# Macaron block: Mamba mixer, spectral attention and two mixture-of-experts feed-forward layers

A Trainium2 kernel in raw Bass, and a series of changes to it. Each change is traced through the code, then its result is given.

The kernel runs segments `i` from -1 to 9 as a software pipeline: one segment interleaves up to four feed-forward calls with the Mamba mixer of one sequence and the attention of another. `segment_steps` builds one list of steps and `number` gives each step its index and semaphore counts; ACT, DVE, PE and Pool each walk that list and run their share of it, while SP reads from it which kinds of step the segment holds. A layer normalization is split into `ln_a` (statistics on DVE, then `var_eps` and `rstd` on Pool), `ln_b` (scaling on DVE) and `ln_c` (PE, ACT and DVE). `stats` and `var_eps` are single buffers, `moments`, `rstd` and `xn` have two slots, and `val`, `act_hi` and `act_lo` are rings of three. Semaphores order the engines inside a segment, and between segments each engine drains and `meet_all` clears the counts.

## The inputs

The reference program's inputs, by name, type and shape:

~~~text
L0_attn_x: float32 [8, 512, 128]
L0_attn_W_in: float32 [512, 128]
L0_attn_conv_w: float32 [256, 4]
L0_attn_conv_b: float32 [256]
L0_attn_W_xproj: float32 [40, 256]
L0_attn_W_dt: float32 [256, 8]
L0_attn_b_dt: float32 [256]
L0_attn_A_log: float32 [256, 16]
L0_attn_D_skip: float32 [256]
L0_attn_W_out: float32 [128, 256]
L0_ffn_Wr: float32 [128, 8]
L0_ffn_W1: float32 [8, 128, 192]
L0_ffn_W2: float32 [8, 192, 128]
L0_ffn_W3: float32 [8, 128, 192]
L1_attn_Wq: float32 [128, 128]
L1_attn_bq: float32 [128]
L1_attn_Wk: float32 [128, 128]
L1_attn_bk: float32 [128]
L1_attn_Wv: float32 [128, 128]
L1_attn_bv: float32 [128]
L1_ffn_router_w: float32 [8, 128]
L1_ffn_experts_bias: float32 [8]
L1_ffn_w1: float32 [8, 128, 256]
L1_ffn_w3: float32 [8, 128, 256]
L1_ffn_w2: float32 [8, 256, 128]
L1_ffn_sw1: float32 [1, 128, 256]
L1_ffn_sw3: float32 [1, 128, 256]
L1_ffn_sw2: float32 [1, 256, 128]
~~~

## The kernel

This version passes the check below. Parts that the changes do not touch are left out, as marked.

~~~python
import concourse.bass as bass
from concourse import mybir
from contextlib import ExitStack
import numpy as np
BATCH, SEQ, DIM = 8, 512, 128
P = 128
TILES = SEQ // P
INNER, HALVES, STATES, TAPS, RANK = 256, 2, 16, 4, 8
EXPERTS = 8
HID0, HID1 = 192, 256
BLOCKS0 = EXPERTS * HID0 // P
BLOCKS1 = (EXPERTS + 1) * HID1 // P
GATES = EXPERTS + 1
PARTS = 3
REAL, IMAG = DIM // 2 + 1, DIM // 2 - 1
LN_EPS, MAG_EPS = 1e-5, 1e-8
COL, _at = {}, 0
for _name, _w in (("r0", EXPERTS), ("r1", EXPERTS), ("up0", BLOCKS0 * P), ("gate0", BLOCKS0 * P),
                  ("down0", BLOCKS0 * P), ("in", 2 * INNER), ("up1", BLOCKS1 * P),
                  ("gate1", BLOCKS1 * P), ("down1", BLOCKS1 * P)):
    COL[_name], _at = _at, _at + _w
SPLIT_COLS = _at
CHUNKS = 8
CHUNK = SPLIT_COLS // CHUNKS
CALLS = {0: dict(layer=0, xin="xb", xout="xc", set=0), 1: dict(layer=1, xin="xe", xout="xe", set=1),
         2: dict(layer=1, xin="xc", xout="xc", set=0), 3: dict(layer=0, xin="xl", xout="xl", set=1)}
MIXER_SET = 2
BLOCKS = (BLOCKS0, BLOCKS1)
HG, RING, LAG = 2, 3, 2
EXP_STATES = 2
MIXER_EXTRA = 2
UNITS = HALVES * STATES
DECAY_RING, SCAN_RING = 8, 5
def selector_at(layer, k):
    if layer == 1:
        return k // 2 * P
    pair, r = divmod(k, 3)
    return (2 * pair * P, 2 * pair * P + P // 2, (2 * pair + 1) * P)[r]
class Step:
    def __init__(self, kind, c=None, k=None, n=None, t=None, b=None, src=None,
                 set=None, layer=None):
        self.kind, self.c, self.k, self.n, self.t, self.b = kind, c, k, n, t, b
        self.src, self.set, self.layer = src, set, layer
        self.x_misc = self.x_mb = 0
def prep_steps(c):
    about = dict(src=CALLS[c]["xin"], set=CALLS[c]["set"], layer=CALLS[c]["layer"])
    return [Step(k, **about) for k in ("ln_a", "ln_b", "ln_c", "rt_a", "rt_b", "rt_c")]
def mamba_steps():
    about = dict(src="xa", set=MIXER_SET)
    m = [Step(k, **about) for k in ("ln_a", "ln_b", "ln_c")] + [Step("m_in")]
    m += [Step("m_conv", t=t) for t in range(TAPS)]
    m += [Step(k) for k in ("m_xp", "m_bc", "m_bc2", "m_dt", "m_sp", "m_sp2", "m_sp3")]
    for n in range(STATES + 2):
        if n % EXP_STATES == 0 and n < STATES:
            m.append(Step("m_exp", n=n))
        m += [Step("m_even", n=n), Step("m_odd", n=n)]
    return m + [Step(k) for k in ("m_z", "m_gate", "m_out")]
def attn_steps():
    about = dict(src="xc", set=MIXER_SET)
    return [Step(k, **about) for k in ("ln_a", "ln_b", "ln_c")] + \
        [Step("a_f", t=t) for t in range(TILES)] + \
        [Step(k) for k in ("a_pow", "a_mag", "a_rec", "a_kv", "a_cum", "a_o", "a_t", "a_i")]
def segment_steps(calls, mamba, attn, next_xa):
    blocks = [(c, k) for c in calls for k in range(BLOCKS[CALLS[c]["layer"]])]
    steps, due = [], []
    mixer = mamba_steps() if mamba else []
    late = (prep_steps(0) if mamba else []) + (attn_steps() if attn else [])
    last = 1 if len(calls) > 1 and 1 in calls else None
    mixer_slots = sum(c != last for c, _ in blocks) + MIXER_EXTRA * (last == 1)
    steps += [Step("x_e")] if calls[0] == 1 else []
    steps += prep_steps(calls[0]) if calls[0] != 0 else []
    chain, opened = [], set()
    def follows(j):
        at = calls.index(blocks[j][0]) + 1
        if at == len(calls) or CALLS[calls[at]]["xin"] == CALLS[blocks[j][0]]["xout"]:
            return None
        return calls[at]
    def step(kind, j):
        c, k = blocks[j]
        return Step(kind, c=c, k=k, b=j)
    def tail(j):
        if j - 2 >= done[0]:
            done[0] = j - 1
            steps.append(step("down", j - 2))
            c, k = blocks[j - 2]
            if k == BLOCKS[CALLS[c]["layer"]] - 1:
                due.append(Step("ye", c=c, b=j - 1))
                due.append(Step("yt", c=c, b=j - 1))
    done = [0]
    for j, (c, k) in enumerate(blocks):
        if due:
            steps.append(due.pop(0))
        if j >= 1 and (j - 1) not in opened:
            steps.append(step("ac", j - 1))
        if ("uh", j) not in opened:
            steps.append(step("uh", j))
        ahead = j + 1 < len(blocks) and (blocks[j + 1][0] == c or follows(j) is not None)
        if ahead:
            if blocks[j + 1][0] != c:
                steps += chain
                chain = []
            steps.append(step("uh", j + 1))
            opened.add(("uh", j + 1))
        steps.append(step("ug", j))
        steps.append(step("cb", j))
        if j >= 1 and (j - 1) not in opened:
            steps.append(step("lo", j - 1))
        tail(j)
        if k == 0:
            chain = prep_steps(follows(j)) if follows(j) is not None else []
        if j == 4 and 1 in calls[1:]:
            steps.append(Step("x_e"))
        if chain and k >= 4:
            steps.append(chain.pop(0))
        if mixer:
            for _ in range(-(-len(mixer) // max(1, mixer_slots - j))):
                steps.append(mixer.pop(0))
        elif c == last and late and k >= 4:
            for _ in range(-(-len(late) // max(1, BLOCKS[CALLS[c]["layer"]] - k))):
                steps.append(late.pop(0))
        if not ahead:
            opened.add(j)
            steps += [step("ac", j), step("lo", j)]
            tail(j + 1)
            tail(j + 2)
            steps += due
            due = []
            if j + 1 < len(blocks):
                steps += prep_steps(blocks[j + 1][0])
    steps += mixer + late
    if next_xa:
        steps.append(Step("x_a"))
    return number(steps, calls)
def lo_on_dve(b):
    return b % 3 == 2
def number(steps, calls):
    misc = mb = mc = 0
    los, lo_at, scaled, x_at, c_at, x_by = [0, 0], {}, {}, {}, {}, {}
    nos = {}
    for s in steps:
        s.misc, s.mb, s.mc = misc, mb, mc
        kind = s.kind
        s.no = nos.get(kind, 0)
        nos[kind] = s.no + 1
        if s.c is not None:
            s.layer, s.set = CALLS[s.c]["layer"], CALLS[s.c]["set"]
            s.nth = calls.index(s.c)
        if kind == "lo":
            by_dve = lo_on_dve(s.b)
            los[by_dve] += 1
            lo_at[s.b] = by_dve, los[by_dve]
        if kind == "down":
            s.lo_dve, s.lo_at = lo_at[s.b]
        if kind == "uh" and s.b >= RING:
            s.lo_dve, s.lo_at = lo_at[s.b - RING]
        if kind == "cb":
            scaled[s.b] = misc + 1
        if kind == "ac":
            s.scaled = scaled[s.b]
        if kind == "ln_a":
            assert nos["ln_a"] - nos.get("ln_c", 0) <= 2
            s.x_misc, s.x_mb = x_by.get(s.src, (0, 0))
        if kind in ("ln_b", "ln_c"):
            assert [t.src for t in steps if t.kind == kind][s.no] == \
                [t.src for t in steps if t.kind == "ln_a"][s.no]
        if kind == "ln_c":
            x_at[s.set] = misc + 1
        if kind == "rt_c":
            c_at[s.set] = misc + 1
        if kind in ("uh", "ug", "rt_a"):
            s.x_at = x_at.get(s.set, 0)
        if kind in ("m_in", "m_z", "a_f"):
            s.x_at = x_at[MIXER_SET]
        if kind == "cb":
            s.c_at = c_at.get(s.set, 0)
        if kind == "x_a":
            s.x_misc, s.x_mb = x_by["xl"]
        if kind == "yt":
            s.xin, s.xout = CALLS[s.c]["xin"], CALLS[s.c]["xout"]
            s.x_misc, s.x_mb = x_by.get(s.xin, (0, 0))
            x_by[s.xout] = (misc + 1, 0)
        if kind in ("m_out", "a_i"):
            s.xin, s.xout = ("xa", "xb") if kind == "m_out" else ("xc", "xc")
            s.x_misc, s.x_mb = x_by.get(s.xin, (0, 0))
            x_by[s.xout] = (0, mb + 1)
        misc += kind in ("ln_c", "rt_a", "rt_c", "cb", "yt")
        mb += kind in ("m_in", "m_z", "m_dt", "m_xp", "m_out", "a_cum", "a_i") or \
            (kind == "m_even" and s.n < STATES) or (kind == "a_f" and s.t % 2 == 0)
        mc += kind in ("m_in", "m_z", "m_dt", "a_t") or \
            (kind == "m_odd" and 1 <= s.n <= STATES) or (kind == "a_f" and s.t % 2 == 1)
    return steps
def macaron_kernel(nc, x_dram, split_dram, proj_dram, xproj_dram, wdt_dram, wout_dram, vec_dram,
                   bias_dram, const_dram, identb_dram, sel_dram, selbc_dram, out_dram):
    f32, r32, bf16, u32 = mybir.dt.float32, mybir.dt.float32r, mybir.dt.bfloat16, mybir.dt.uint32
    ALU, ACT = mybir.AluOpType, mybir.ActivationFunctionType
    ctx = ExitStack()
    with ctx:
        def sb(name, shape, dt=f32):
            return ctx.enter_context(nc.sbuf_tensor(name, shape, dt))
        def bank(name):
            return ctx.enter_context(nc.psum_tensor(name, [P, SEQ], f32))
# ... lines 202 to 219 left out
        X = {n: sb(n, [P, TILES, DIM]) for n in ("xl", "xa", "xb", "xc", "xe")}
# ... lines 221 to 262 left out
        dt_lo = b_sb[0:RANK, 0, :]
        def piece(flat, at, *dims):
            n = int(np.prod(dims))
            ap = flat[:, at:at + n]
            if len(dims) == 2:
                return ap.rearrange("p (a b) -> p a b", a=dims[0])
            return ap.rearrange("p (a b c) -> p a b c", a=dims[0], b=dims[1])
        spec = piece(scan_flat, 0, TILES, 3, DIM)
        kv = piece(scan_flat, 3 * SEQ, TILES, DIM)
# ... lines 272 to 282 left out
        (h_full, g_full, silu_done, act_done, hi_done, lo_done, lo_by_dve, lo_by_pool, down_done, y_copied,
         misc_full, misc_free, mb_full, mb_free, mc_full, mc_free, ln_stats, ln_rstd, ln_xn,
         ln_hi, gap_ready, th_ready, comb_ready, xl_loaded, xe_final, xe_ready, out_stored,
         pad_zeroed, tap_done, u_ready, dtlo_ready, bc_copied, bc_hi, bc_rest_ready, bc_mid_ready,
# ... lines 287 to 289 left out
         pool_chain, arrived) = of_segment = [ctx.enter_context(nc.semaphore(name)) for name in (
            "h_full", "g_full", "silu_done", "act_done", "hi_done", "lo_done", "lo_by_dve", "lo_by_pool", "down_done",
            "y_copied", "misc_full", "misc_free", "mb_full", "mb_free", "mc_full",
            "mc_free", "ln_stats", "ln_rstd", "ln_xn", "ln_hi", "gap_ready", "th_ready",
            "comb_ready", "xl_loaded", "xe_final", "xe_ready", "out_stored", "pad_zeroed", "tap_done",
            "u_ready", "dtlo_ready", "bc_copied", "bc_hi", "bc_rest_ready", "bc_mid_ready", "bc_ready",
# ... lines 296 to 299 left out
        go_sync, go_act, go_dve, go_pe = go = [ctx.enter_context(nc.semaphore(f"go_{e}"))
                                               for e in ("sync", "act", "dve", "pe")]
        w_loaded = [ctx.enter_context(nc.semaphore(f"w_loaded{j}")) for j in range(2)]
        small_loaded = ctx.enter_context(nc.semaphore("small_loaded"))
        block = ctx.enter_context(nc.Block())
        class Count:
            def __init__(self):
                self.n = 0
            def up(self):
                self.n += 1
                return self.n
        def preloaded(i):
            return isinstance(i, int) and i == -1
        def steps_of(i):
            calls = [c for c, on in ((0, 1 <= i <= BATCH), (3, -1 <= i <= BATCH - 2),
                                     (2, 1 <= i <= BATCH), (1, 2 <= i <= BATCH + 1)) if on]
            return segment_steps(calls, 0 <= i < BATCH, 1 <= i <= BATCH, 3 in calls)
        LOOP_FROM, LOOP_TO = 3, BATCH - 1
        def run(e, segment):
            for i in range(-1, LOOP_FROM):
                segment(i, steps_of(i))
            full = steps_of(LOOP_FROM)
            with e.Fori(LOOP_FROM, LOOP_TO) as i:
                segment(i, full)
            for i in range(LOOP_TO, BATCH + 2):
                segment(i, steps_of(i))
# ... lines 326 to 331 left out
        def _(sp):
# ... lines 333 to 344 left out
            def segment(i, steps):
                kinds = {(s.kind, s.c) for s in steps}
                if ("ug", 3) in kinds and not preloaded(i):
                    sp.dma_start(X["xl"][:, :, :],
                                 x_dram[i + 1].rearrange("(t p) d -> p t d", p=P)) \
                        .then_inc(xl_loaded, 16)
                if not isinstance(i, int) or i >= 3:
                    sp.dma_start(out_dram[i - 3].rearrange("(t p) d -> p t d", p=P),
                                 X["xe"][:, :, :]).then_inc(out_stored, 16)
                    sp.wait_ge(out_stored, 16)
                if ("ug", 3) in kinds and not preloaded(i):
                    sp.wait_ge(xl_loaded, 16)
                if isinstance(i, int) and i == BATCH + 1:
# ... lines 358 to 367 left out
        def _(pe):
            def mm3(out, w, x, first, last):
                nc.tensor.matmul(out, w[0], x[0], start=first, stop=False)
                nc.tensor.matmul(out, w[0], x[1], start=False, stop=False)
                return nc.tensor.matmul(out, w[1], x[0], start=False, stop=last)
            def weights(name, k, width=P):
                c = COL[name] + k * width
                return w_hi[:, c:c + width], w_lo[:, c:c + width]
            pe.wait_ge(small_loaded, 16 * len(small))
            pe.wait_ge(bc_copied, 1)
            for j in range(3):
# ... lines 379 to 388 left out
            def segment(i, steps):
                for s in steps:
                    k = s.kind
                    if k in ("ln_c", "rt_a", "rt_c", "cb", "yt"):
                        if k == "ln_c":
                            pe.wait_ge(ln_xn, s.no + 1)
                        if k == "rt_c":
                            pe.wait_ge(comb_ready, s.no + 1)
                        if k == "yt":
                            pe.wait_ge(y_copied, s.nth + 1)
# ... lines 399 to 502 left out
                    elif k == "a_f":
                        if s.x_at > 0:
                            pe.wait_ge(misc_free, s.x_at)
                        ps, full, free, uses = (m_b, mb_full, mb_free, s.mb) if s.t % 2 == 0 \
                            else (m_c, mc_full, mc_free, s.mc)
                        if uses > 0:
                            pe.wait_ge(free, uses)
# ... lines 510 to 512 left out
                    elif k == "a_cum":
# ... lines 514 to 516 left out
                        for t in range(TILES):
                            for v in range(t + 1):
                                ins = nc.tensor.matmul(m_b[:, t * P:(t + 1) * P],
                                                       tri if v == t else ones, kv[:, v, :],
                                                       start=v == 0, stop=v == t)
                        ins.then_inc(mb_full, 1)
# ... lines 523 to 544 left out
        def _(act):
            for j in range(CHUNKS):
                act.wait_ge(w_loaded[j % 2], 16 * (j // 2 + 1))
                nc.scalar.activation(w_hi[:, j * CHUNK:(j + 1) * CHUNK],
                                     staging[:, (j % 2) * CHUNK:(j % 2 + 1) * CHUNK],
                                     ACT.Copy).then_inc(hi_done, 1)
            act.wait_ge(small_loaded, 16 * len(small))
            nc.scalar.activation(a_neg[:, :, :], a_log, ACT.Exp).then_inc(act_chain, 1)
            act.wait_ge(mb_full, 1)
# ... lines 554 to 559 left out
            def segment(i, steps):
                for s in steps:
# ... lines 562 to 566 left out
                    elif k == "rt_a":
                        act.wait_ge(gap_ready, s.no + 1)
                        nc.scalar.activation(th[:, :], gap[:, :], ACT.Tanh, scale=0.5) \
                            .then_inc(th_ready, 1)
# ... lines 571 to 574 left out
                    elif k == "uh":
                        act.wait_ge(h_full, s.b + 1)
                        if s.b >= RING:
                            if s.lo_dve:
                                act.wait_ge(lo_by_dve, s.lo_at)
                            else:
                                act.wait_ge(lo_by_pool, s.lo_at)
                        nc.scalar.activation(val[:, s.b % RING, :], h_ps[s.b % HG][:, :], ACT.Silu) \
# ... lines 583 to 593 left out
                    elif k in ("m_in", "m_z", "m_dt"):
                        for h, (ps, full, free, uses) in enumerate(((m_b, mb_full, mb_free, s.mb),
                                                                    (m_c, mc_full, mc_free, s.mc))):
                            act.wait_ge(full, uses + 1)
                            if k == "m_in":
                                ins = nc.scalar.activation(x_in[:, h, TAPS - 1:], ps[:, :], ACT.Copy)
                            elif k == "m_z":
                                ins = nc.scalar.activation(dt[:, h, :], ps[:, :], ACT.Silu)
                            else:
                                ins = nc.scalar.activation(dt_pre[:, h, :], ps[:, :], ACT.Identity,
                                                           bias=b_dt[:, h, :])
                            ins.then_inc(free, 1)
                    elif k == "m_conv" and s.t == TAPS - 1:
                        for h in range(HALVES):
                            act.wait_ge(tap_done, HALVES * s.t + h + 1)
# ... lines 609 to 640 left out
                    elif k == "m_exp":
                        act.wait_ge(dt_ready, 1)
                        act.wait_ge(dtu_ready, 1)
                        for unit in range(HALVES * s.n, HALVES * (s.n + EXP_STATES)):
# ... lines 645 to 647 left out
                            nc.scalar.activation(decay[:, unit % DECAY_RING, 1:], dt[:, h, 1:], ACT.Exp,
                                                 scale=a_neg[:, h, n:n + 1]) \
                                .then_inc(decay_ready, 1)
                    elif k == "m_even" and s.n < STATES:
                        act.wait_ge(mb_full, s.mb + 1)
                        if 2 * s.n - 2 > 0:
# ... lines 654 to 675 left out
        def _(dve):
# ... lines 677 to 680 left out
            nc.vector.memset(minus_half[:, :], -0.5)
            for j in range(CHUNKS):
                cols = slice(j * CHUNK, (j + 1) * CHUNK)
                dve.wait_ge(hi_done, j + 1)
                tt(w_lo[:, cols], staging[:, (j % 2) * CHUNK:(j % 2 + 1) * CHUNK],
                   w_hi[:, cols].bitcast(f32), ALU.subtract).then_inc(lo_done, 1)
            dve.wait_ge(small_loaded, 16 * len(small))
            for j in range(3):
                ins = ts(bias_cols[:, j * DIM:(j + 1) * DIM], ones, proj[:, 4 * DIM + j:4 * DIM + j + 1],
                         None, ALU.mult)
            ins.then_inc(bc_copied, 1)
            dve.wait_ge(act_chain, 1)
            ts(a_neg[:, :, :], a_neg[:, :, :], -1.0, None, ALU.mult)
            dve.wait_ge(ln_hi, 1)
            tt(wf_lo[:, :], m_b[:, 0:3 * DIM], wf_hi[:, :].bitcast(f32), ALU.subtract)
            dve.drain()
            dve.sem_inc(arrived, 1)
            dve.wait_ge(go_dve, 1)
            dve.sem_clear(go_dve)
            re, im, re1 = slice(0, REAL), slice(REAL, DIM), slice(1, 1 + IMAG)
            def segment(i, steps):
                count = Count()
                for s in steps:
                    k = s.kind
                    if k == "ln_a":
                        if s.x_misc:
                            dve.wait_ge(misc_free, s.x_misc)
                        if s.x_mb:
                            dve.wait_ge(mb_free, s.x_mb)
                        if s.src == "xl" and not preloaded(i):
                            dve.wait_ge(xl_loaded, 16)
                        if s.src == "xe":
                            dve.wait_ge(xe_ready, 1)
                        if s.no - 1 > 0:
                            dve.wait_ge(ln_rstd, s.no - 1)
                        for t in range(TILES):
                            ins = nc.vector.bn_stats(stats[:, t, :], X[s.src][:, t, :])
                        ins.then_inc(dve_chain, 1)
                        dve.wait_ge(dve_chain, count.up())
                        for t in range(TILES):
                            ins = nc.vector.bn_aggr(moments[:, s.no % 2, t, :], stats[:, t, :])
                        ins.then_inc(ln_stats, 1)
                    elif k == "ln_b":
                        dve.wait_ge(ln_rstd, s.no + 1)
                        for t in range(TILES):
                            ins = ts(xn[:, s.no % 2, t, :], X[s.src][:, t, :],
                                     moments[:, s.no % 2, t, 0:1], rstd[:, s.no % 2, t:t + 1],
                                     ALU.subtract, ALU.mult)
                        ins.then_inc(ln_xn, 1)
                    elif k == "ln_c":
                        dve.wait_ge(ln_hi, s.no + 1)
                        tt(xt_lo[:, s.set, :], misc[:, :], xt_hi[:, s.set, :].bitcast(f32), ALU.subtract) \
                            .then_inc(misc_free, 1)
                    elif k == "rt_a":
                        dve.wait_ge(misc_full, s.misc + 1)
                        bias = router_bias[:, s.layer, :].unsqueeze(1).to_broadcast([P, TILES, EXPERTS])
                        tt(logits[:, :, :], misc[:, 0:TILES * EXPERTS]
                           .rearrange("p (t e) -> p t e", t=TILES), bias, ALU.add) \
                            .then_inc(misc_free, 1)
                        dve.wait_ge(misc_free, s.misc + 1)
                        for t in range(TILES):
                            ins = nc.vector.max(top[:, t, :], logits[:, t, :])
                        ins.then_inc(dve_chain, 1)
                        dve.wait_ge(dve_chain, count.up())
                        tt(gap[:, :], top[:, :, 0], top[:, :, 1], ALU.subtract) \
                            .then_inc(gap_ready, 1)
                        for t in range(TILES):
# ... lines 748 to 753 left out
                    elif k == "rt_b":
                        dve.wait_ge(th_ready, s.no + 1)
                        ts(pair_w[:, :, 0], th[:, :], 0.25, 0.25, ALU.mult, ALU.add)
                        ts(pair_w[:, :, 1], th[:, :], -0.25, 0.25, ALU.mult, ALU.add) \
# ... lines 758 to 788 left out
                    elif k == "ac":
# ... lines 790 to 793 left out
                        tt(val[:, r, :], val[:, r, :], g_ps[s.b % HG][:, :], ALU.mult) \
                            .then_inc(act_done, 1)
                    elif k == "lo" and lo_on_dve(s.b):
                        dve.wait_ge(hi_done, s.b + 1)
                        r = s.b % RING
                        tt(act_lo[:, r, :], val[:, r, :], act_hi[:, r, :].bitcast(f32), ALU.subtract) \
                            .then_inc(lo_by_dve, 1)
                    elif k == "yt":
                        if s.x_misc:
                            dve.wait_ge(misc_free, s.x_misc)
                        if s.x_mb:
                            dve.wait_ge(mb_free, s.x_mb)
                        if s.xin == "xl" and not preloaded(i):
                            dve.wait_ge(xl_loaded, 16)
                        if s.xin == "xe":
                            dve.wait_ge(xe_ready, 1)
                        dve.wait_ge(misc_full, s.misc + 1)
                        tt(X[s.xout][:, :, :], X[s.xin][:, :, :],
                           misc[:, :].rearrange("p (t d) -> p t d", t=TILES), ALU.add) \
                            .then_inc(misc_free, 1)
                        if s.c == 1 and isinstance(i, int) and i == BATCH + 1:
                            dve.wait_ge(misc_free, s.misc + 1)
                            dve.sem_inc(xe_final, 1)
# ... lines 817 to 825 left out
                    elif k == "m_conv":
# ... lines 827 to 831 left out
                        for h in range(HALVES):
                            src, dst = conv[(j + 1) % 2][:, h, :], conv[j % 2][:, h, :]
                            taken = x_in[:, h, j:j + SEQ], conv_w[:, h, j:j + 1]
                            if j == 0:
                                ts(dst, *taken, None, ALU.mult).then_inc(tap_done, 1)
                            else:
                                dve.wait_ge(tap_done, HALVES * (j - 1) + h + 1)
                                stt(dst, *taken, src, ALU.mult, ALU.add).then_inc(tap_done, 1)
# ... lines 840 to 859 left out
                    elif k in ("m_even", "m_odd"):
                        unit = 2 * s.n - (2 if k == "m_even" else 1)
                        if 0 <= unit < UNITS:
                            dve.wait_ge(decay_ready, unit + 1)
# ... lines 864 to 868 left out
                        if 0 <= unit - 1 < UNITS:
# ... lines 870 to 874 left out
                            ins = tt(scan[:, r, :], scan[:, r, :], m_c[:, :], ALU.mult)
                            ins.then_inc(mc_free if done % 2 else hc_even, 1)
                    elif k in ("m_out", "a_i"):
                        if s.x_misc:
# ... lines 879 to 885 left out
                    elif k == "a_f":
                        ps, full, free, uses = (m_b, mb_full, mb_free, s.mb) if s.t % 2 == 0 \
                            else (m_c, mc_full, mc_free, s.mc)
                        dve.wait_ge(full, uses + 1)
                        tt(spec[:, s.t].rearrange("p n d -> p (n d)"), ps[:, 0:3 * DIM], spec_bias[:, :],
# ... lines 891 to 923 left out
                        if s.mb > 0:
                            dve.wait_ge(mb_free, s.mb)
                        tt(spec_out[:, :, re1], spec_out[:, :, re1], prod[0], ALU.add)
                        tt(spec_out[:, :, im], spec_out[:, :, im], prod[1], ALU.subtract) \
                            .then_inc(out_spec_ready, 1)
                dve.drain()
                dve.sem_inc(arrived, 1)
                dve.wait_ge(go_dve, 1)
                dve.sem_clear(go_dve)
            run(dve, segment)
        @block.gpsimd
        def _(pool):
            tt = nc.gpsimd.tensor_tensor
            def meet_all():
                pool.drain()
                pool.wait_ge(arrived, len(go))
                pool.sem_clear(range(of_segment[0].num, of_segment[-1].num + 1))
                for sem in go:
                    pool.sem_inc(sem, 1)
            meet_all()
            def segment(i, steps):
                count = Count()
                def drive(s, unit):
                    n, h = divmod(unit, HALVES)
                    if s.mb + (s.kind == "m_even") > 0:
                        pool.wait_ge(mb_free, s.mb + (s.kind == "m_even"))
                    if unit - SCAN_RING + 1 > 0:
                        pool.wait_ge(y_added, unit - SCAN_RING + 1)
                    tt(scan[:, unit % SCAN_RING, :], dtu[:, h, :], b_sb[:, n % 2, :], ALU.mult) \
                        .then_inc(drive_ready, 1)
                for s in steps:
                    k = s.kind
                    if k == "ln_a":
                        pool.wait_ge(ln_stats, s.no + 1)
                        nc.gpsimd.tensor_scalar(var_eps[:, :], moments[:, s.no % 2, :, 1], LN_EPS,
                                                None, ALU.add).then_inc(pool_chain, 1)
                        pool.wait_ge(pool_chain, count.up())
                        tt(rstd[:, s.no % 2, :], var_eps[:, :], minus_half[:, :], ALU.pow) \
                            .then_inc(ln_rstd, 1)
                    elif k == "lo" and not lo_on_dve(s.b):
                        pool.wait_ge(hi_done, s.b + 1)
                        r = s.b % RING
                        tt(act_lo[:, r, :], val[:, r, :], act_hi[:, r, :].bitcast(f32), ALU.subtract) \
                            .then_inc(lo_by_pool, 1)
                    elif k == "m_in":
                        nc.gpsimd.memset(x_in[:, :, 0:TAPS - 1], 0.0).then_inc(pad_zeroed, 1)
                    elif k == "m_sp2":
                        pool.wait_ge(dt_ready, 1)
                        nc.gpsimd.memset(decay[:, :, 0:1], 0.0)
                        tt(dtu[:, :, :], dt[:, :, :], u[:, :, :], ALU.mult).then_inc(dtu_ready, 1)
                    elif k == "m_even" and s.n < STATES:
                        if s.n == 0:
                            pool.wait_ge(dtu_ready, 1)
                        drive(s, 2 * s.n)
                    elif k == "m_odd":
                        for unit in (2 * s.n - 4, 2 * s.n - 3):
                            if unit < 0:
                                continue
                            h, r = unit % HALVES, unit % SCAN_RING
                            pool.wait_ge(y_started, HALVES)
                            if h == 0:
                                pool.wait_ge(hc_even, unit // 2 + 1)
                            else:
                                if s.mc > 0:
                                    pool.wait_ge(mc_free, s.mc)
                            if unit - 1 > 0:
                                pool.wait_ge(y_added, unit - 1)
                            tt(u[:, h, :], u[:, h, :], scan[:, r, :], ALU.add) \
                                .then_inc(y_added, 1)
                        if s.n < STATES:
                            drive(s, 2 * s.n + 1)
                    elif k == "m_gate":
                        if s.mb > 0:
                            pool.wait_ge(mb_free, s.mb)
                        if s.mc > 0:
                            pool.wait_ge(mc_free, s.mc)
                        pool.wait_ge(y_added, UNITS)
                        tt(u[:, :, :], u[:, :, :], dt[:, :, :], ALU.mult).then_inc(yz_ready, 1)
                    elif k == "a_pow":
                        pool.wait_ge(sq_ready, 1)
                        pairs = power[:, :, :, 1:1 + IMAG]
                        tt(pairs, pairs, power[:, :, :, REAL:DIM], ALU.add) \
                            .then_inc(power_ready, 1)
                    elif k == "a_mag":
                        pool.wait_ge(mag_ready, 1)
                        nc.gpsimd.tensor_scalar(mag, mag, MAG_EPS, None, ALU.add) \
                            .then_inc(pool_chain, 1)
                        pool.wait_ge(pool_chain, count.up())
                        tt(rkv, mag[:, :, 1, :], mag[:, :, 2, :], ALU.mult) \
                            .then_inc(mags_ready, 1)
                meet_all()
            run(pool, segment)
def kernel(**inputs):
    import numpy as _np
# ... lines 1018 to 1020 left out
    def rows(w):
        n = w.shape[0] // P
        return w.reshape(n, P, -1).transpose(1, 0, 2).reshape(P, -1)
    def halves(v):
        return v.reshape(HALVES, P, -1).transpose(1, 0, 2)
    def ups(w):
        return w.transpose(1, 0, 2).reshape(DIM, -1)
    def with_shared(w, sw):
        return _np.concatenate([a["L1_ffn_" + w], a["L1_ffn_" + sw]], axis=0)
    split = _np.concatenate([
        a["L0_ffn_Wr"], a["L1_ffn_router_w"].T, ups(a["L0_ffn_W1"]), ups(a["L0_ffn_W3"]),
# ... lines 1032 to 1048 left out
    const = _np.concatenate([_np.eye(P), _np.triu(_np.ones((P, P))), idft, _np.ones((P, P)),
                             _np.tile(_np.arange(EXPERTS), (P, 1))], axis=1).astype(_np.float32)
# ... lines 1051 to 1064 left out
    arrays = {name: _np.ascontiguousarray(v) for name, v in arrays.items()}
    nc = _bacc.Bacc("TRN2", target_bir_lowering=False, num_devices=1)
    args = [nc.dram_tensor(name, v.shape, mybir.dt.from_np(v.dtype), kind="ExternalInput").ap()
            for name, v in arrays.items()]
    out = nc.dram_tensor("out_dram", (BATCH, SEQ, DIM), mybir.dt.float32, kind="ExternalOutput").ap()
    macaron_kernel(nc, *args, out)
    r = _run(nc, [arrays], core_ids=[0])
    return r.results[0]["out_dram"]
~~~

## The check

Each version is built for the chip and then run in the instruction-level simulator with its race detector on. The run must end, and the outputs must be finite and agree with the reference within bounds. A version can fail by a data race (a PSUM bank conflict among them), a semaphore race, a deadlock, NaN or inf, wrong values, a read of memory that it has not written, or a refusal by the build. The simulator fills memory that was never written with NaN and refuses most reads of bytes that still belong to an earlier tile.

## Change 1, to the kernel above

~~~diff
--- before.py
+++ after.py
@@ -28,6 +28,7 @@
 BLOCKS = (BLOCKS0, BLOCKS1)
 HG, RING, LAG = 2, 3, 2
 EXP_STATES = 2
+SCAN_SLOTS = (12, 42)
 MIXER_EXTRA = 2
 UNITS = HALVES * STATES
 DECAY_RING, SCAN_RING = 8, 5
@@ -64,7 +65,9 @@
     blocks = [(c, k) for c in calls for k in range(BLOCKS[CALLS[c]["layer"]])]
     steps, due = [], []
     mixer = mamba_steps() if mamba else []
-    late = (prep_steps(0) if mamba else []) + (attn_steps() if attn else [])
+    late, other = attn_steps() if attn else [], prep_steps(0) if mamba else []
+    for at, s in enumerate(other):
+        late.insert(min(len(late), 2 * at + 1), s)
     last = 1 if len(calls) > 1 and 1 in calls else None
     mixer_slots = sum(c != last for c, _ in blocks) + MIXER_EXTRA * (last == 1)
     steps += [Step("x_e")] if calls[0] == 1 else []
@@ -115,7 +118,7 @@
         if mixer:
             for _ in range(-(-len(mixer) // max(1, mixer_slots - j))):
                 steps.append(mixer.pop(0))
-        elif c == last and late and k >= 4:
+        elif c == last and late and k >= 3:
             for _ in range(-(-len(late) // max(1, BLOCKS[CALLS[c]["layer"]] - k))):
                 steps.append(late.pop(0))
         if not ahead:
@@ -132,7 +135,7 @@
         steps.append(Step("x_a"))
     return number(steps, calls)
 def lo_on_dve(b):
-    return b % 3 == 2
+    return b % 2 == 1 if SCAN_SLOTS[0] <= b < SCAN_SLOTS[1] else False
 def number(steps, calls):
     misc = mb = mc = 0
     los, lo_at, scaled, x_at, c_at, x_by = [0, 0], {}, {}, {}, {}, {}
@@ -711,6 +714,8 @@
                             dve.wait_ge(xl_loaded, 16)
                         if s.src == "xe":
                             dve.wait_ge(xe_ready, 1)
+                        if s.no > 0:
+                            dve.wait_ge(ln_stats, s.no)
                         if s.no - 1 > 0:
                             dve.wait_ge(ln_rstd, s.no - 1)
                         for t in range(TILES):
@@ -954,6 +959,8 @@
                 for s in steps:
                     k = s.kind
                     if k == "ln_a":
+                        if s.no > 0:
+                            pool.wait_ge(ln_rstd, s.no)
                         pool.wait_ge(ln_stats, s.no + 1)
                         nc.gpsimd.tensor_scalar(var_eps[:, :], moments[:, s.no % 2, :, 1], LN_EPS,
                                                 None, ALU.add).then_inc(pool_chain, 1)
~~~

The change alternates `attn_steps` with `prep_steps(0)` in `late`, starts `late` at `k >= 3`, gives `lo` to DVE by `SCAN_SLOTS`, and adds `ln_stats` and `ln_rstd` waits in `ln_a`. Two things are to be checked: whether the `yt` that writes `X["xc"]` precedes the first `late` step reading it, and whether `stats` and `var_eps` are rewritten only after the previous `ln_a` has read them.

In a full segment the blocks of call 2 are `j` 24 to 41 and those of call 1 are 42 to 59. `tail(43)` emits `down` 41 and puts `ye` and `yt` in `due`. `ye` is popped at the top of `j` 44 and `yt` at the top of `j` 45, which is `k` 3. The `late` pops stand further down in that iteration, so `yt` comes first, and `x_by` makes `ln_a` wait for its `misc_free`. With calls 0, 2, 1 the same `yt` falls on `j` 33, again `k` 3. In segment 1, without call 1, `steps += due` precedes `late`.

Where both lists are present, `late` now opens with two `ln_a` steps, numbers n and n + 1. For n + 1 DVE waits `ln_stats` at `s.no`, the count that the last `bn_aggr` of n raises, before `bn_stats` rewrites `stats`. Pool waits `ln_rstd` at `s.no`, raised by the `pow` of n, before it rewrites `var_eps`. Each count comes from the engine's own earlier step, so no circle forms.

`number`, DVE and Pool all ask `lo_on_dve(s.b)`, so the counters follow the new split.

Verdict: it passes the check.

Result: the version passed the check.

## Change 2, on top of change 1

~~~diff
--- before.py
+++ after.py
@@ -65,9 +65,7 @@
     blocks = [(c, k) for c in calls for k in range(BLOCKS[CALLS[c]["layer"]])]
     steps, due = [], []
     mixer = mamba_steps() if mamba else []
-    late, other = attn_steps() if attn else [], prep_steps(0) if mamba else []
-    for at, s in enumerate(other):
-        late.insert(min(len(late), 2 * at + 1), s)
+    late = (prep_steps(0) if mamba else []) + (attn_steps() if attn else [])
     last = 1 if len(calls) > 1 and 1 in calls else None
     mixer_slots = sum(c != last for c, _ in blocks) + MIXER_EXTRA * (last == 1)
     steps += [Step("x_e")] if calls[0] == 1 else []
@@ -959,8 +957,6 @@
                 for s in steps:
                     k = s.kind
                     if k == "ln_a":
-                        if s.no > 0:
-                            pool.wait_ge(ln_rstd, s.no)
                         pool.wait_ge(ln_stats, s.no + 1)
                         nc.gpsimd.tensor_scalar(var_eps[:, :], moments[:, s.no % 2, :, 1], LN_EPS,
                                                 None, ALU.add).then_inc(pool_chain, 1)
~~~

The change puts `prep_steps(0)` wholly before `attn_steps` in `late` again and removes Pool's wait on `ln_rstd` in `ln_a`. Two things are to be checked: whether every segment places an `ln_b` between consecutive `ln_a` steps, so that `ln_stats` orders Pool's rewrite of `var_eps` after the previous `pow`, and whether every step reading `X["xb"]` or `X["xc"]` follows the step writing it.

Every builder emits `ln_a` directly before its `ln_b`. In a full segment the mixer pops two steps per block at first, so its `ln_a` and `ln_b` both fall in `j` 0. `chain` starts only at `k >= 4` with one step per block and is used up by `k` 9. During call 1 `follows` returns None, so only `late` adds normalizations. Hence an `ln_b` of number n stands before `ln_a` n + 1. That `ln_b` holds DVE at `dve.wait_ge(ln_rstd, s.no + 1)` until the `pow` of n is done. Only afterwards does `bn_aggr` raise `ln_stats` to n + 2, the count Pool awaits before rewriting `var_eps`.

The mixer's 62 steps over 44 slots end with `m_out` at `j` 43, and `prep_steps(0)` starts at `j` 45; its `ln_a` waits `mb_free` at `s.x_mb`. The `yt` for `X["xc"]` is popped at the top of `j` 45. The attention `ln_a` is the seventh `late` step, two per block, so it falls on `j` 48. In segment 7, with calls 0, 2, 1, the places are `j` 31, 33, 33 and 36, in the same order; segment 8 has no mixer, and its attention `ln_a` falls on `j` 33, after the `yt` at the top.

Verdict: it passes the check.

Result: the version passed the check.

## Change 3, on top of change 1

~~~diff
--- before.py
+++ after.py
@@ -959,8 +959,6 @@
                 for s in steps:
                     k = s.kind
                     if k == "ln_a":
-                        if s.no > 0:
-                            pool.wait_ge(ln_rstd, s.no)
                         pool.wait_ge(ln_stats, s.no + 1)
                         nc.gpsimd.tensor_scalar(var_eps[:, :], moments[:, s.no % 2, :, 1], LN_EPS,
                                                 None, ALU.add).then_inc(pool_chain, 1)
~~~

The change removes Pool's wait on `ln_rstd` at the start of `ln_a` and keeps the alternating order of `late`. Two things are to be checked: whether DVE's remaining waits before it raises `ln_stats` imply that the previous `pow` has finished reading `var_eps`, and whether `rstd[:, s.no % 2, :]` is rewritten only after the `ln_b` two normalizations earlier has read it.

In segment 1 the calls are 0, 3, 2 and `ln_a` is numbered 0 for the mixer, 1 and 2 for calls 3 and 2, then 3 for attention and 4 for `prep_steps(0)`. The alternating `late` places 4 directly after 3, before `ln_b` 3. For number 4 DVE waits `ln_stats` at 4, which means `bn_aggr` 3 is done, and `ln_rstd` at 3, which means the `pow` of 0 to 2 is done. Neither count depends on `pow` 3. DVE can therefore raise `ln_stats` to 5, Pool's only wait before `tensor_scalar` 4 rewrites `var_eps`, while `pow` 3 still reads it. The wait on `pool_chain` comes after that write.

`rstd` holds: `pow` 4 writes slot 0, last read by `ln_b` 2, and the assert on open normalizations puts `ln_c` 2, with its waits on `ln_xn` and `ln_hi`, before `ln_a` 4.

By the Trainium skill's GPSIMD Engine Reference a core finishes its share of one Pool instruction before starting the next, and these two use the same partitions. A chip would not be harmed, but the race detector finds `var_eps` rewritten with no semaphore showing that `pow` 3 has read it.

Verdict: it fails with a data race.

Result: the version failed with a data race.

~~~text
RaceCondition: Single-core race (core 0)
WRITE(var_eps) without proper synchronization with prior op READ(var_eps) which is Pool instruction #208, but this WRITE is only synchronized with Pool instructions through #207.
Prior Instruction I-14176 :  PL TensorTensor wait:S[pool_chain]>=4 out=[dt.float32@rstd_set+4:[[8, 128], [1, 4]]] in=[dt.float32@var_eps_set:[[4, 128], [1, 4]], dt.float32@minus_half_set:[[4, 128], [1, 4]]] op=AluOpType.pow  update:S[ln_rstd]++1
[cut]
~~~

## Change 4, on top of change 2

~~~diff
--- before.py
+++ after.py
@@ -712,8 +712,6 @@
                             dve.wait_ge(xl_loaded, 16)
                         if s.src == "xe":
                             dve.wait_ge(xe_ready, 1)
-                        if s.no > 0:
-                            dve.wait_ge(ln_stats, s.no)
                         if s.no - 1 > 0:
                             dve.wait_ge(ln_rstd, s.no - 1)
                         for t in range(TILES):
~~~

The change removes DVE's wait on `ln_stats` before `bn_stats` in `ln_a`, with `late` in sequential order. Two things are to be checked: whether an `ln_b` with its `ln_rstd` wait stands between any two `ln_a` steps, so that `bn_aggr` has read `stats` before it is rewritten, and whether `var_eps` is rewritten only after the previous `pow` has read it.

`stats` is one buffer, written by `bn_stats` and read by `bn_aggr`. In a full segment `ln_a` is numbered 0 for the mixer, 1 to 3 for calls 3, 2 and 1, 4 for `prep_steps(0)` and 5 for attention. The mixer's `ln_a` and `ln_b` fall in `j` 0, `chain` begins at `k` 4, and `late` begins in call 1, where `chain` is empty. So `ln_b` n always stands before `ln_a` n + 1. The order then closes by semaphores: `bn_aggr` n raises `ln_stats` to n + 1, Pool waits for it, and its `pow` raises `ln_rstd` to n + 1. DVE's `ln_b` n waits for that count before DVE reaches the next `bn_stats`. The aggregate has read `stats` by then.

Pool rewrites `var_eps` in `ln_a` n + 1 after `pool.wait_ge(ln_stats, s.no + 1)`, a count of n + 2. DVE raises it with `bn_aggr` n + 1, behind the `ln_b` n wait on `ln_rstd`, so `pow` n has finished reading. For `ln_a` 5 that is `ln_rstd` at 5, then `ln_stats` at 6. Both buffers stay ordered with the remaining waits.

Verdict: it passes the check.

Result: the version passed the check.

## Change 5, to the kernel above

~~~diff
--- before.py
+++ after.py
@@ -28,6 +28,7 @@
 BLOCKS = (BLOCKS0, BLOCKS1)
 HG, RING, LAG = 2, 3, 2
 EXP_STATES = 2
+SCAN_SLOTS = (12, 42)
 MIXER_EXTRA = 2
 UNITS = HALVES * STATES
 DECAY_RING, SCAN_RING = 8, 5
@@ -64,7 +65,9 @@
     blocks = [(c, k) for c in calls for k in range(BLOCKS[CALLS[c]["layer"]])]
     steps, due = [], []
     mixer = mamba_steps() if mamba else []
-    late = (prep_steps(0) if mamba else []) + (attn_steps() if attn else [])
+    late, other = attn_steps() if attn else [], prep_steps(0) if mamba else []
+    for at, s in enumerate(other):
+        late.insert(min(len(late), 2 * at + 1), s)
     last = 1 if len(calls) > 1 and 1 in calls else None
     mixer_slots = sum(c != last for c, _ in blocks) + MIXER_EXTRA * (last == 1)
     steps += [Step("x_e")] if calls[0] == 1 else []
~~~

The change alternates the steps of `attn_steps` and `prep_steps(0)` in `late` and defines `SCAN_SLOTS`, leaving the engines' waits as they are. Two things are to be checked: whether `bn_stats` of one `ln_a` rewrites `stats` only after `bn_aggr` of the preceding `ln_a` has finished, and whether Pool rewrites `var_eps` only after the preceding `pow` has read it.

With attention absent, as in segment 0, the insertions into an empty list keep the order of `prep_steps(0)`. Segment 1 is the first with both lists. Its calls are 0, 3, 2, so `ln_a` 0 is the mixer's and 1 and 2 belong to calls 3 and 2. `late` then begins with the attention `ln_a`, number 3, and the `ln_a` on `xb`, number 4, side by side. Before `bn_stats` 4 DVE waits `ln_rstd` at `s.no - 1`, which is 3 and covers the normalizations 0 to 2. The `ln_b` 3, which would wait for `ln_rstd` at 4, now comes after `ln_a` 4. The `dve_chain` wait in `ln_a` 3 precedes its `bn_aggr`. So `bn_stats` 4 overwrites `stats` with no semaphore showing that `bn_aggr` 3 has read it, and the Trainium skill's VectorE page says the drain between DVE operations is no data-visibility fence.

`var_eps` has the same fault: Pool waits only `ln_stats` at 5, which does not imply `pow` 3. That write needs DVE to pass `bn_stats` 4 first, so the race on `stats` is met first.

Verdict: it fails with a data race.

Result: the version failed with a data race.

~~~text
RaceCondition: Single-core race (core 0)
WRITE(stats) without proper synchronization with prior op READ(stats) which is DVE instruction #528, but this WRITE is only synchronized with DVE instructions through #527.
Prior Instruction I-10223 : DVE BNStatsAggregate wait:S[dve_chain]>=24 out=[dt.float32@moments_set+8:[[16, 128], [1, 2]]] in=[dt.float32@stats_set:[[24, 128], [1, 6]]] 
Current Instruction I-10229 : DVE BNStats wait:S[ln_rstd]>=3 out=[dt.float32@stats_set:[[24, 128], [1, 6]]] in=[dt.float32@xb_set:[[512, 128], [1, 128]]] 
~~~

## Change 6, on top of change 1

~~~diff
--- before.py
+++ after.py
@@ -714,8 +714,6 @@
                             dve.wait_ge(xl_loaded, 16)
                         if s.src == "xe":
                             dve.wait_ge(xe_ready, 1)
-                        if s.no > 0:
-                            dve.wait_ge(ln_stats, s.no)
                         if s.no - 1 > 0:
                             dve.wait_ge(ln_rstd, s.no - 1)
                         for t in range(TILES):
~~~

The change removes DVE's wait on `ln_stats` before `bn_stats` in `ln_a`, while `late` keeps its alternating order. Two things are to be checked: whether the remaining waits ensure that the preceding `bn_aggr` has read `stats` before `bn_stats` rewrites it, and whether `moments[:, s.no % 2]` is rewritten only after Pool and `ln_b` have read its earlier contents.

The alternating `late` starts with two `ln_a` steps. In segment 1, with calls 0, 3, 2, the mixer and calls 3 and 2 use numbers 0 to 2, so attention is number 3 and the one on `xb` is number 4. After the removal DVE's waits before `bn_stats` 4 are `mb_free` for `xb`, which concerns the earlier `m_out`, and `ln_rstd` at `s.no - 1`, which is 3. That count is reached by the `pow` of 0, 1 and 2. It says nothing of normalization 3, whose `bn_aggr` were issued just before. `dve_chain` in step 3 was awaited before those aggregates, and `ln_b` 3, with its wait for `ln_rstd` at 4, comes after step 4. So `bn_stats` 4 writes `stats` with no count that shows the aggregates of 3 complete, which is a data race by the check.

`moments` is not at fault. Number 4 uses slot 0, last used by number 2. `ln_rstd` at 3 covers Pool's read, and the assert on open normalizations puts `ln_c` 2, and with it `ln_b` 2, before `ln_a` 4. `var_eps` also keeps Pool's `ln_rstd` wait at `s.no`.

Verdict: it fails with a data race.

Result: the version failed with a data race.

~~~text
RaceCondition: Single-core race (core 0)
WRITE(stats) without proper synchronization with prior op READ(stats) which is DVE instruction #521, but this WRITE is only synchronized with DVE instructions through #520.
Prior Instruction I-10209 : DVE BNStatsAggregate wait:S[dve_chain]>=24 out=[dt.float32@moments_set+8:[[16, 128], [1, 2]]] in=[dt.float32@stats_set:[[24, 128], [1, 6]]] 
Current Instruction I-10215 : DVE BNStats wait:S[ln_rstd]>=3 out=[dt.float32@stats_set:[[24, 128], [1, 6]]] in=[dt.float32@xb_set:[[512, 128], [1, 128]]] 
~~~

## Change 7, on top of change 1

~~~diff
--- before.py
+++ after.py
@@ -118,7 +118,7 @@
         if mixer:
             for _ in range(-(-len(mixer) // max(1, mixer_slots - j))):
                 steps.append(mixer.pop(0))
-        elif c == last and late and k >= 3:
+        elif c == last and late and k >= 4:
             for _ in range(-(-len(late) // max(1, BLOCKS[CALLS[c]["layer"]] - k))):
                 steps.append(late.pop(0))
         if not ahead:
~~~

The change starts issuing `late` steps in the last call at `k >= 4` instead of `k >= 3`, keeping their alternating order. Two things are to be checked: whether the redistributed `ln_a`, `ln_b` and `ln_c` steps keep at most two normalizations open over the two slots of `xn` and `moments`, and whether the `yt` writing `X["xc"]` comes before the attention `ln_a` that reads it.

From `k` 4 there are 14 blocks of call 1 for 21 `late` steps, so two are popped per block at first. `k` 4 takes the attention `ln_a` and the preparation's `ln_a`, `k` 5 the two `ln_b`, `k` 6 the two `ln_c`. In a full segment their numbers are 4 and 5, after 0 to 3 for the mixer and calls 3, 2 and 1, all closed by then. Two are open, which the assert allows, and they take slots 0 and 1 of `xn` and `moments`. The `ln_c` of 2 and 3, the former users, stand earlier with their waits on `ln_xn` and `ln_hi`. Number 5 also waits `ln_stats` at 5 before rewriting `stats`, and Pool waits `ln_rstd` at 5 before rewriting `var_eps`.

For `X["xc"]`, `tail(43)` puts `ye` and `yt` in `due`; they are popped at `j` 44 and 45. Call 1 starts at `j` 42, so `k` 4 is `j` 46, one block after `yt`. With calls 0, 2, 1 the places are `j` 33 and 34. The attention `ln_a` waits `misc_free` at the count `x_by` took from that `yt`.

Verdict: it passes the check.

Result: the version passed the check.
